# A change to a kernel

A Trainium2 kernel in raw Bass. Each change is traced through the code before it is run; then its result is given, and at the end why.

## The inputs

From the reference program:

~~~python
kernel_name = 'mk_early_fusion_d1_tok_img1024_r4_aae693'
~~~

The reference program's inputs, by name, type and shape:

~~~text
x: float32 [64, 3, 96, 96]
txt: float32 [64, 77, 256]
L0_tok_W: float32 [256, 768]
L0_tok_b: float32 [256]
L0_tok_cls_token: float32 [1, 1, 256]
L0_tok_pos_enc: float32 [1, 37, 256]
L0_attn_W_in: float32 [256, 1024]
L0_attn_conv_w: float32 [512, 4]
L0_attn_conv_b: float32 [512]
L0_attn_W_x: float32 [512, 48]
L0_attn_W_dt: float32 [16, 512]
L0_attn_b_dt: float32 [512]
L0_attn_A_log: float32 [512, 16]
L0_attn_D: float32 [512]
L0_attn_W_out: float32 [512, 256]
L0_ffn_index_b: int32 [512]
L0_ffn_index_t: int32 [512]
L0_ffn_sw1: float32 [128, 256]
L0_ffn_sb1: float32 [128]
L0_ffn_sw2: float32 [128, 256]
L0_ffn_sb2: float32 [128]
L0_ffn_sw3: float32 [256, 128]
L0_ffn_sb3: float32 [256]
L0_ffn_s_ln_g: float32 [128]
L0_ffn_s_ln_b: float32 [128]
L0_ffn_sg_w: float32 [1, 256]
L0_ffn_sg_b: float32 [1]
L0_ffn_eg_w: float32 [8, 256]
L0_ffn_eg_b: float32 [8]
L0_ffn_exp_bias: float32 [8]
L0_ffn_ew1: float32 [8, 128, 256]
L0_ffn_eb1: float32 [8, 128]
L0_ffn_ew2: float32 [8, 128, 256]
L0_ffn_eb2: float32 [8, 128]
L0_ffn_ew3: float32 [8, 256, 128]
L0_ffn_eb3: float32 [8, 256]
L0_ffn_sel_ln_g: float32 [128]
L0_ffn_sel_ln_b: float32 [128]
~~~

## The kernel

This version passes the check below. Parts that the changes do not touch are left out, as marked.

~~~python
from contextlib import ExitStack
import concourse.bass as bass
from concourse import mybir
ALU = mybir.AluOpType
ACT = mybir.ActivationFunctionType
AX = mybir.AxisListType
F32 = mybir.dt.float32
I32 = mybir.dt.int32
P = 128
EPS = 1e-5
BIG = 1e30
A_TOP = -1e-26
ON_POOL = (1, 4, 6, 9, 13)
def fusion_kernel(nc, x_patches, txt_t, tok_w, tok_b, cls_t, pos_t, w_in, conv_w, conv_b, w_x, w_dt, b_dt,
                  a_log, d_skip, w_out, index_b, index_t, sw1, sb1, sw2, sb2, sw3, sb3, s_ln_g, s_ln_b,
                  gate_w, sg_b, eg_b, exp_bias, ew1, eb1, ew2, eb2, ew3, eb3, sel_ln_g, sel_ln_b, out):
    GROUPS, _, FK, IMG2 = x_patches.shape
    SEQ = 2
    IMG = IMG2 // SEQ
    TXT = txt_t.shape[-1]
    T = 1 + IMG + TXT
    TOK = SEQ * T
    DM = out.shape[2]
    DC = DM // P
    DI = d_skip.shape[0] * d_skip.shape[1]
    CH = DI // P
    NQ = 4
    DQ = P // NQ
# ... lines 29 to 33 left out
    TAPS = conv_w.shape[2]
    PAD = TAPS - 1
    R = w_dt.shape[0]
    H = sw3.shape[0]
    BATCH = GROUPS * SEQ
    ROWS = BATCH * T
    XRING, SLOTS, HRING = 8, 2, 4
# ... lines 41 to 43 left out
    E = gate_w.shape[2] - 1
# ... lines 45 to 53 left out
    with ExitStack() as whole:
        def sem(name):
            return whole.enter_context(nc.semaphore(name))
        def sb_in(stack, name, shape, dt=F32):
            return stack.enter_context(nc.sbuf_tensor(name, shape, dt))
        psum = whole.enter_context(nc.psum_tensor("psum", [P, 8, 512], F32))
# ... lines 60 to 70 left out
        with ExitStack() as ctx:
# ... lines 72 to 79 left out
            cb = sb("cb", [P, CH])
            conv_d = sb("conv_d", [P, CH, TAPS, P])
# ... lines 82 to 108 left out
            xs = sb("xs", [P, 2, CH, TOK])
            sz = sb("sz", [P, 2, CH, TOK])
# ... lines 111 to 126 left out
            gate = sb("gate", [P, SEQ, H])
# ... lines 128 to 167 left out
            a2 = in_delta[:, 0:2 * E * H].rearrange("p (m e h) -> p m e h", m=2, e=E)
            hg = in_delta[:, 2 * E * H:2 * E * H + MT * DM].rearrange("p (m d) -> p m d", m=MT)
            hot_t = in_delta[0:E, 2 * E * H + MT * DM:2 * E * H + MT * DM + MT * P].rearrange("e (m t) -> e m t", m=MT)
            in_u = u4[:].rearrange("p h j c t -> p (h j c t)")
            at = in_u[:, 0:2 * E * H].rearrange("p (m e h) -> p m e h", m=2, e=E)
            xm = in_u[:, 2 * E * H:2 * E * H + MT * DM].rearrange("p (m d) -> p m d", m=MT)
            in_ring = xr[:].rearrange("p k j t -> p (k j t)")
            a1 = in_ring[:, 0:MT * E * H].rearrange("p (m e h) -> p m e h", m=MT, e=E)
            zt = in_ring[:, MT * E * H:(MT + 2) * E * H].rearrange("p (m e t) -> p m e t", m=2, e=E)
            res = in_ring[:, (MT + 2) * E * H:(MT + 2) * E * H + MT * DM].rearrange("p (m d) -> p m d", m=MT)
# ... lines 178 to 182 left out
            flat = psum[:].rearrange("p b t -> p (b t)")
            YB, AB, BB, CB = 4, 5, 6, 7
            def slot(k):
                lo = (k % SLOTS) * 1024
                return flat[:, lo:lo + UNIT]
            def pair(bank):
                return psum[:, bank, 0:2 * TOK].rearrange("p (c t) -> p c t", c=2)
# ... lines 190 to 196 stand in the diff
            var_ps = psum[:, CB, 0:TOK]
# ... lines 198 to 203 stand in the diff
            conv_in = sem("conv_in")
            const_in = sem("const_in")
            const_pool = sem("const_pool")
# ... lines 207 to 225 left out
            hot_mm = sem("hot_mm")
            hot_ev = sem("hot_ev")
            h12_mm = sem("h12_mm")
# ... lines 229 to 235 stand in the diff
            eb3_mm = sem("eb3_mm")
            eb3_done = sem("eb3_done")
            hot_rs = sem("hot_rs")
# ... lines 239 to 266 left out
            xs_done = sem("xs_done")
            z_mm = sem("z_mm")
            sz_done = sem("sz_done")
# ... lines 270 to 280 left out
            delta_done = sem("delta_done")
# ... lines 282 to 292 left out
            h2_ev = sem("h2_ev")
# ... lines 294 to 297 left out
            lv2_done = sem("lv2_done")
            rs2_done = sem("rs2_done")
            x2t_mm = sem("x2t_mm")
# ... lines 301 to 306 stand in the diff
            mv3_done = sem("mv3_done")
            ve3_done = sem("ve3_done")
            rs3_done = sem("rs3_done")
            vt_mm = sem("vt_mm")
            vt_ev = sem("vt_ev")
# ... lines 312 to 315 left out
            conv_loads = [(win[:], w_in), (cw[:], conv_w), (cb[:], conv_b)]
            const_loads = [
                (wx[:], w_x), (wdt[32:32 + R, :], w_dt),
                (wdt[32 + R:33 + R, :], b_dt), (a_neg[:], a_log), (dsk[:], d_skip), (wout[:], w_out),
                (w12[:, :, 0:H], sw1), (w12[:, :, H:2 * H], sw2), (w3[:], sw3),
                (b12[:, 0:H], sb1.partition_broadcast(P)), (b12[:, H:2 * H], sb2.partition_broadcast(P)),
# ... lines 322 to 328 left out
            DVE_CONV = DVE_TOKENS + CH * TAPS
            CONST_DVE = DVE_CONV + 7 + CH
            def need(e, semaphore, value):
                if not isinstance(value, int) or value > 0:
                    e.wait_ge(semaphore, value)
            def runs(g):
                return not isinstance(g, int) or 0 <= g < GROUPS
# ... lines 336 to 356 left out
            with nc.Block() as block:
                @block.sync
                def _(sp):
# ... lines 360 to 390 left out
                    def body(i, r):
# ... lines 392 to 404 left out
                        if runs(i + 1):
                            for half in range(2):
                                sp.wait_ge(delta_done, 2 * i + 3 + half)
# ... lines 408 to 418 left out
                        if runs(i - 1):
                            sp.wait_ge(h2_ev, i)
# ... lines 421 to 442 left out
                    def expert_biases():
                        sp.wait_ge(conv_mm, 2 * GROUPS)
# ... lines 445 to 447 left out
                    sp.wait_ge(out_out, 16 * (GROUPS - 2))
                    for g in (GROUPS - 2, GROUPS - 1):
# ... lines 450 to 452 left out
                    sp.wait_ge(h2_out, 16 * GROUPS)
                    sp.wait_ge(out_out, 16 * GROUPS)
                @block.tensor
                def _(pe):
                    def project(p, bank, at):
                        for c in range(2):
                            for k in range(DC):
                                mm = pe.matmul(bank[:, c], win[:, k, at + c * P:at + (c + 1) * P], xh[:, p, k],
                                               start=(k == 0), stop=(k == DC - 1))
                        return mm
# ... lines 463 to 468 stand in the diff
                                               start=(k == 0), stop=(k == FK - 1))
                        mm.then_inc(tok_mm, 1)
                    def center(g, r):
                        pe.wait_ge(img_done, g + 1)
                        pe.wait_ge(txt_in, 16 * SEQ * (g + 1))
                        for c in range(DC):
                            for k in range(DC):
                                mm = pe.matmul(pair(CB)[:, c], (cent_d if c == k else neg_mean)[:], h0[:, r, k],
                                               start=(k == 0), stop=(k == DC - 1))
                        mm.then_inc(cent_mm, 1)
                    def var(g):
                        pe.wait_ge(sq_done, g + 1)
                        for k in range(DC):
                            mm = pe.matmul(var_ps, mean_w[:], sq[:, k], start=(k == 0), stop=(k == DC - 1))
                        mm.then_inc(var_mm, 1)
                    def proj_x(g, p, half):
                        if half == 0:
                            pe.wait_ge(xh_done, g + 1)
                        elif runs(g - 4):
                            pe.wait_ge(x2t_ev, g - 3)
                        else:
                            need(pe, delta_done, 2 * g)
# ... lines 491 to 518 stand in the diff
                            mm = pe.matmul(dbl_ps, wx[:, c], xs[:, p, c], start=(c == 0), stop=(c == CH - 1))
                        mm.then_inc(dbl_mm, 1)
                    def proj_delta(g):
# ... lines 522 to 531 stand in the diff
                                               dbl[32:33 + R, :], start=True, stop=True)
                            mm.then_inc(dt_mm, 1)
                        if isinstance(g, int) and g == 0:
                            fold_means()
                    def reduce_states(i, r, k):
                        c, n = k // NI, k % NI
                        y_ps = pair(YB)[:, c % 2]
                        if k % (2 * NI) == 0:
                            need(pe, y_done, CH // 2 * i + c // 2)
                        if n == 0:
                            pe.matmul(y_ps, skip_w[:, c], xs[:, r % 2, c], start=True, stop=False)
                        product_done(pe, i, k)
                        for j in range(J):
                            mm = pe.matmul(y_ps[j * DQ:(j + 1) * DQ], fold[:], xr[:, k % XRING, j],
                                           start=False, stop=(n == NI - 1))
                        mm.then_inc(red_mm, 1)
                    def out_proj(g, r):
                        pe.wait_ge(y_done, CH // 2 * (g + 1))
                        if runs(g + 2):
                            pe.wait_ge(delta_done, 2 * g + 5)
                        else:
                            pe.wait_ge(o_done, g - 1)
                        for s in range(SEQ):
# ... lines 555 to 557 left out
                            for c in range(CH):
                                mm = pe.matmul(h2_ps[:, s], y[:, r % 2, c, s * T:(s + 1) * T], wout[:, c],
                                               start=False, stop=(c == CH - 1))
                        mm.then_inc(h2_mm, 1)
                    def h2_turn(g):
# ... lines 563 to 572 stand in the diff
                        mm.then_inc(x2t_mm, 1)
                    def ffn_in(g):
                        pe.wait_ge(x2t_ev, g + 1)
                        if runs(g + 1):
                            pe.wait_ge(h2_ev, g + 2)
                        else:
                            pe.wait_ge(o_done, g)
                        for s in range(SEQ):
                            for k in range(DC):
                                pe.matmul(f12_ps[:, s], x2t[:, k, s], w12[:, k], start=(k == 0), stop=False)
                            mm = pe.matmul(f12_ps[:, s], ones[0:1, 0:T], b12[0:1], start=False, stop=True)
# ... lines 584 to 594 stand in the diff
                    def body(i, r):
                        p = r % 2
                        for k in range(UNITS):
                            if runs(i):
# ... lines 599 to 606 left out
                                ffn_out(i - 3)
                            if k == 3 and runs(i + 1):
                                proj_delta(i + 1)
                            if k == 7 and runs(i + 2):
# ... lines 611 to 623 stand in the diff
                            if k == 12 and runs(i + 1):
# ... lines 625 to 633 stand in the diff
                        tokens(0)
                        pe.wait_ge(const_dve, DVE_TOKENS)
                        center(0, 0)
                        var(0)
# ... lines 638 to 643 left out
                    def fold_means():
                        pe.wait_ge(const_in, CONST_IN)
                        pe.wait_ge(const_dve, CONST_DVE)
                        for o in range(DC):
                            for k in range(DC):
                                pe.matmul(psum[:, 0, o * 2 * H:(o + 1) * 2 * H], (cent_d if o == k else neg_mean)[:], w12[:, k],
                                          start=(k == 0), stop=(k == DC - 1))
                        pe.matmul(psum[:, 1, 0:DM], cent_h, gw3, start=True, stop=True)
                        pe.matmul(psum[:, 1, DM:2 * DM], lnb_row, w3[:], start=True, stop=True).then_inc(const_pe, 1)
                    over_steps(pe, body, first)
                    ga, gz = GROUPS - 2, GROUPS - 1
                    def turn_rows(m):
# ... lines 656 to 658 left out
                        for k in range(DC):
                            mm = pe.transpose(psum[:, YB, k * P:(k + 1) * P], xm[:, m, k * P:(k + 1) * P], ident[:])
                        mm.then_inc(xmt_mm, 1)
                    def gates(m):
# ... lines 663 to 665 left out
                        for k in range(DC):
                            mm = pe.matmul(psum[:, CB, m * (1 + E):(m + 1) * (1 + E)], xmt[:, k, m], gw[:, k],
                                           start=(k == 0), stop=(k == DC - 1))
                        mm.then_inc(gate_mm, 1)
                    def hidden(m, j):
                        if m >= 1:
                            pe.wait_ge(a_done, 2 * m - 1 + j)
                        for half in range(2):
                            for k in range(DC):
                                mm = pe.matmul(psum[:, 2 * j + half, :], xmt[:, k, m],
                                               (e1, e2)[j][:, k, half * 512:(half + 1) * 512],
                                               start=(k == 0), stop=(k == DC - 1))
                        mm.then_inc(h12_mm, 1)
                    def turn_hot():
                        pe.wait_ge(gate_step, GATE_STEPS)
                        for m in range(MT):
                            mm = pe.transpose(psum[0:E, CB, m * P:(m + 1) * P], hot[:, m], ident[:])
                        mm.then_inc(hot_mm, 1)
                    def bias_rows():
                        pe.wait_ge(pool_c, 4)
                        for x in range(E):
                            mm = pe.matmul(psum[0:E, CB, 0:DM], selb_e[:, x], e3[:, x], start=(x == 0), stop=(x == E - 1))
                        mm.then_inc(eb3_mm, 1)
                    def turn_out(m):
# ... lines 690 to 692 left out
                        else:
                            pe.wait_ge(o_done, GROUPS)
                        for x in range(E):
                            mm = pe.transpose(psum[:, 4 + x // 4, (x % 4) * P:(x % 4 + 1) * P], a1[:, m, x], ident[:])
                        mm.then_inc(zt_mm, 1)
                    def expert_out(m):
# ... lines 699 to 704 left out
                        for x in range(E):
                            mm = pe.matmul(psum[:, BB + m % 2, 0:DM], zt[:, m % 2, x], e3[:, x], start=False, stop=(x == E - 1))
                        mm.then_inc(e3_mm, 1)
# ... lines 708 to 735 left out
                def _(act):
                    def exps(i, p, k):
# ... lines 738 to 746 left out
                        else:
                            need(act, c_dve, N_DVE * step + ON_DVE.index(back) + 1)
                        for j in range(J):
                            ins = nc.scalar.activation(slot(k)[:, j * TOK:(j + 1) * TOK], delta4[:, c // 2, j, c % 2], ACT.Exp,
                                                       scale=a_neg[:, c, j, n:n + 1])
                        ins.then_inc(exp_done, 1)
                    def center_out(g, p):
                        act.wait_ge(cent_mm, g + 1)
                        need(act, z_mm, 2 * g - 2)
                        nc.scalar.activation(xh[:, p], pair(CB), ACT.Copy).then_inc(cent_done, 1)
                    def square(g):
                        nc.scalar.activation(sq[:], pair(CB), ACT.Square).then_inc(sq_done, 1)
                    def rstd_out(g):
                        act.wait_ge(var_mm, g + 1)
                        nc.scalar.activation(lnv[:], var_ps, ACT.Ln, bias=eps[:, 0:1]).then_inc(lnv_done, 1)
                        act.wait_ge(lnv_done, g + 1)
                        nc.scalar.activation(rstd_ps, lnv[:], ACT.Exp, scale=-0.5).then_inc(rstd_done, 1)
                    def x_out(g, half):
                        act.wait_ge(xi_mm, 2 * g + 1 + half)
                        need(act, conv_mm, 2 * g - 1 + half)
                        nc.scalar.activation(xi[:, 2 * half:2 * half + 2, :, PAD:],
                                             x_bank(half).rearrange("p c (s t) -> p c s t", s=SEQ), ACT.Copy).then_inc(xi_ev, 1)
                    def x_silu(g, p, half):
                        act.wait_ge(conv_mm, 2 * g + 1 + half)
# ... lines 771 to 782 stand in the diff
                        nc.scalar.activation(dbl[0:2 * NS + R, :], dbl_ps, ACT.Copy).then_inc(dbl_ev, 1)
                    def softplus_abs(g):
                        for half in range(2):
                            act.wait_ge(dt_mm, 2 * g + 1 + half)
                            need(act, delta_done, 2 * g)
                            nc.scalar.activation(soft[:, 2 * half:2 * half + 2], dt_bank(half), ACT.Abs).then_inc(abs_done, 1)
                    def softplus_exp(g):
                        act.wait_ge(abs_done, 2 * g + 2)
                        nc.scalar.activation(soft[:], soft[:], ACT.Exp, scale=-1.0).then_inc(spe_done, 1)
                    def softplus_ln(g):
                        act.wait_ge(spe_done, g + 1)
                        nc.scalar.activation(soft[:], soft[:], ACT.Ln, bias=1.0).then_inc(spl_done, 1)
                    def h2_copy(g):
                        act.wait_ge(h2_mm, g + 1)
                        need(act, h2_out, 16 * g)
                        need(act, h2b_done, g)
                        need(act, h2n_done, g)
                        need(act, st2_done, g)
                        nc.scalar.activation(h2[0:T], h2_ps, ACT.Copy).then_inc(h2_ev, 1)
                    def ln2_rstd(g):
                        act.wait_ge(mv2_done, g + 1)
                        nc.scalar.activation(lv2[0:T], mv2[0:T, :, 1], ACT.Ln, bias=eps[0:T, 0:1]).then_inc(lv2_done, 1)
                        act.wait_ge(lv2_done, g + 1)
                        nc.scalar.activation(rs2[0:T], lv2[0:T], ACT.Exp, scale=-0.5).then_inc(rs2_done, 1)
                    def h2_scale(g):
                        act.wait_ge(rs2_done, g + 1)
                        need(act, x2t_mm, g)
                        for s in range(SEQ):
                            ins = nc.scalar.activation(h2n[0:T, s], h2[0:T, s], ACT.Copy, scale=rs2[0:T, s:s + 1])
                        ins.then_inc(h2n_done, 1)
# ... lines 813 to 821 stand in the diff
                    def window(i, p):
                        if runs(i + 2):
# ... lines 824 to 831 stand in the diff
                            z_silu(i + 1, 1 - p, 1)
                        act.preload_act_table_set("natural_log_exp_and_others")
                    WINDOW = 15
                    def body(i, r):
                        p = r % 2
# ... lines 837 to 843 stand in the diff
                            if k == 5 and runs(i + 2):
                                center_out(i + 2, p)
                            if k == 6 and runs(i + 2):
                                square(i + 2)
                            if k == 6 and runs(i + 1):
                                softplus_abs(i + 1)
                            if k == 7 and runs(i + 1):
                                softplus_exp(i + 1)
# ... lines 852 to 867 stand in the diff
                                window(i, p)
                    def first():
                        act.preload_act_table_set("natural_log_exp_and_others")
# ... lines 871 to 874 left out
                        x_out(0, 0)
                        x_out(0, 1)
                        act.wait_ge(const_in, CONST_IN)
                        nc.scalar.activation(a_neg[:], a_neg[:], ACT.Exp).then_inc(const_act, 1)
# ... lines 879 to 885 left out
                    def expert_rstd(m):
                        act.wait_ge(lnm, 2 * m + 2)
                        nc.scalar.activation(mlv[:, m:m + 1], mmv[:, m, 1:2], ACT.Ln, bias=eps[:, 0:1]).then_inc(mlv_done, 1)
                        act.wait_ge(mlv_done, m + 1)
                        nc.scalar.activation(mrs[:, m:m + 1], mlv[:, m:m + 1], ACT.Exp, scale=-0.5).then_inc(mrs_done, 1)
                    def rows_copy(m):
                        act.wait_ge(xmt_mm, m + 1)
                        nc.scalar.activation(xmt[:, :, m], psum[:, YB, 0:DC * P].rearrange("p (k t) -> p k t", k=DC),
                                             ACT.Copy).then_inc(xmt_ev, 1)
                    def affine(m):
                        act.wait_ge(hot_rs, 4 * m + 4)
                        for x in range(E):
                            ins = nc.scalar.activation(a1[:, m, x], a1[:, m, x], ACT.Identity,
                                                       bias=ebs[:, m, x:x + 1], scale=ers[:, m, x:x + 1])
                        ins.then_inc(zn_done, 1)
                    def zt_copy(m):
                        act.wait_ge(zt_mm, m + 1)
                        if m >= 2:
# ... lines 904 to 914 stand in the diff
                    x2t_copy(gz)
                    for m in range(MT):
                        expert_rstd(m)
                    for m in range(MT):
                        rows_copy(m)
                    act.wait_ge(gate_step, 1)
# ... lines 921 to 937 stand in the diff
                            affine(m + 1)
                @block.vector
                def _(dve):
                    def scan(i, k):
# ... lines 942 to 945 left out
                        nc.vector.tensor_tensor_scan(x if k in ON_POOL else slot(k), slot(k), x, 0.0,
                                                     ALU.mult, ALU.add).then_inc(scan_done, 1)
                    def times_c(i, p, k):
# ... lines 949 to 953 left out
                        nc.vector.tensor_tensor(xr[:, k % XRING], slot(k).rearrange("p (j t) -> p j t", j=J),
                                                cbc[:, p, k % NI].unsqueeze(1).to_broadcast([P, J, TOK]),
                                                ALU.mult).then_inc(c_dve, 1)
                    def y_out(g, p, half):
                        dve.wait_ge(red_mm, UNITS * g + 2 * NI * (half + 1))
                        need(dve, h2_mm, g - 1)
                        nc.vector.tensor_tensor(y[:, p, 2 * half:2 * half + 2], pair(YB), sz[:, p, 2 * half:2 * half + 2],
                                                ALU.mult).then_inc(y_done, 1)
                    def image_tokens(g, r):
                        dve.wait_ge(tok_mm, g + 1)
                        nc.vector.tensor_tensor(
                            h0[:, r].rearrange("p c (s t) -> p c s t", s=SEQ)[:, :, :, 1:1 + IMG],
                            tok_ps.rearrange("p c (s t) -> p c s t", s=SEQ),
                            pos[:, :, 1:].unsqueeze(2).to_broadcast([P, DC, SEQ, IMG]), ALU.add).then_inc(img_done, 1)
                    def normalize(g, p):
                        dve.wait_ge(rstd_done, g + 1)
                        dve.wait_ge(cent_done, g + 1)
                        nc.vector.tensor_tensor(xh[:, p], xh[:, p], rstd_ps.unsqueeze(1).to_broadcast([P, DC, TOK]),
                                                ALU.mult).then_inc(xh_done, 1)
                    def delta_out(g):
                        dve.wait_ge(spl_done, g + 1)
                        for half in range(2):
                            need(dve, u_done, 2 * g)
                            need(dve, delta_in[half], 16 * NQ * g)
                            nc.vector.scalar_tensor_tensor(out=delta[:, 2 * half:2 * half + 2], in0=dt_bank(half), scalar=0.0,
                                                           in1=soft[:, 2 * half:2 * half + 2], op0=ALU.max,
                                                           op1=ALU.add).then_inc(delta_done, 1)
                        if isinstance(g, int) and g == 0:
                            means_out()
                    def ln2_stats(g):
                        dve.wait_ge(h2_ev, g + 1)
                        for s in range(SEQ):
                            ins = nc.vector.bn_stats(st2[0:T, s], h2[0:T, s])
                        ins.then_inc(st2_done, 1)
                    def ln2_ready(g):
                        dve.wait_ge(st2_done, g + 1)
                        need(dve, lv2_done, g)
                    def ln2_moments(g):
                        for s in range(SEQ):
# ... lines 993 to 998 stand in the diff
                    def ln3_stats(g):
                        dve.wait_ge(v_done, g + 1)
                        for s in range(SEQ):
                            ins = nc.vector.bn_stats(st3[0:T, s], vv[0:T, s])
                        ins.then_inc(st3_done, 1)
                    def ln3_ready(g):
                        dve.wait_ge(st3_done, g + 1)
                        need(dve, ve3_done, g)
                    def ln3_moments(g):
                        for s in range(SEQ):
                            ins = nc.vector.bn_aggr(mv3[0:T, s], st3[0:T, s])
                        ins.then_inc(mv3_done, 1)
                    def ffn_residual(g, p):
# ... lines 1012 to 1014 left out
                        for s in range(SEQ):
                            ins = nc.vector.scalar_tensor_tensor(out=ob[0:T, p, s], in0=f3_ps[:, s], scalar=rs3[0:T, s:s + 1],
                                                                 in1=ob[0:T, p, s], op0=ALU.mult, op1=ALU.add)
                        ins.then_inc(o_done, 1)
                    def body(i, r):
                        p = r % 2
                        q = 1 - p
                        for k in range(UNITS):
# ... lines 1023 to 1041 left out
                                ln3_moments(i - 3)
                            if k == 4 and runs(i - 3):
                                ffn_residual(i - 3, q)
                            if k == 11 and runs(i - 1):
# ... lines 1046 to 1054 stand in the diff
                        count[0] += 1
                        ins.then_inc(idx_step, 1)
                        dve.wait_ge(idx_step, count[0])
                    def rows():
                        dve.wait_ge(idx_in, 32)
                        index(nc.vector.tensor_copy(pos_f[:], raw[:]))
                        for j, size in ((0, BATCH), (1, T)):
                            index(nc.vector.tensor_scalar(tmp_f[:, j], pos_f[:, j], 0.0, float(size), ALU.is_lt, ALU.mult))
                            index(nc.vector.tensor_tensor(pos_f[:, j], pos_f[:, j], tmp_f[:, j], ALU.add))
                            index(nc.vector.tensor_scalar(tmp_f[:, j], pos_f[:, j], 0.0, float(size - 1), ALU.max, ALU.min))
                            index(nc.vector.tensor_tensor(ok_f[:, j], tmp_f[:, j], pos_f[:, j], ALU.is_equal))
                        index(nc.vector.scalar_tensor_tensor(out=row_f[:], in0=tmp_f[:, 0], scalar=float(T), in1=tmp_f[:, 1],
                                                             op0=ALU.mult, op1=ALU.add))
                        index(nc.vector.tensor_tensor(ok_f[:, 0], ok_f[:, 0], ok_f[:, 1], ALU.mult))
                        index(nc.vector.tensor_scalar(ok_f[:, 0], ok_f[:, 0], -float(2 * ROWS), float(2 * ROWS), ALU.mult, ALU.add))
                        index(nc.vector.tensor_tensor(to_f[:], row_f[:], ok_f[:, 0], ALU.add))
# ... lines 1071 to 1074 left out
                    def const(ins):
                        done[0] += 1
                        ins.then_inc(const_dve, 1)
# ... lines 1078 to 1120 left out
                    def means_out():
                        dve.wait_ge(const_pe, 1)
                        nc.vector.tensor_copy(w12[:], psum[:, 0, 0:2 * DM].rearrange("p (k h) -> p k h", k=DC)).then_inc(const_ev, 1)
                        nc.vector.tensor_copy(w3[:], psum[:, 1, 0:DM]).then_inc(const_ev, 1)
                        nc.vector.tensor_tensor(b3[:], psum[:, 1, DM:2 * DM], b3[:], ALU.add).then_inc(const_ev, 1)
# ... lines 1126 to 1131 left out
                    def expert_rows(m):
                        dve.wait_ge(mrs_done, m + 1)
                        nc.vector.tensor_scalar(xm[:, m], hg[:, m], mmv[:, m, 0:1], mrs[:, m:m + 1],
                                                ALU.subtract, ALU.mult).then_inc(xm_done, 1)
                    ga, gz = GROUPS - 2, GROUPS - 1
# ... lines 1137 to 1140 left out
                    nc.vector.tensor_tensor(eb3x, psum[0:E, CB, 0:DM], eb3r, ALU.add).then_inc(eb3_done, 1)
# ... lines 1142 to 1148 left out
                    def choose(ins):
                        steps[0] += 1
                        ins.then_inc(gate_step, 1)
# ... lines 1152 to 1157 left out
                    choose(nc.vector.tensor_scalar(sc[:], sc[:], 1.0, None, ALU.add))
                    choose(nc.vector.reciprocal(sc[:], sc[:]))
                    choose(nc.vector.tensor_tensor(biased[:], sc[:, :, 1:], xb[:].unsqueeze(1).to_broadcast([P, MT, E]), ALU.add))
# ... lines 1161 to 1163 left out
                    choose(nc.vector.tensor_tensor(hot[:], hot[:], prio[:].unsqueeze(1).to_broadcast([P, MT, E]), ALU.mult))
                    choose(nc.vector.tensor_reduce(best[:], hot[:], AX.X, ALU.max))
                    choose(nc.vector.tensor_tensor(hot[:], hot[:], best[:].unsqueeze(2).to_broadcast([P, MT, E]), ALU.is_equal))
                    choose(nc.vector.tensor_tensor(biased[:], hot[:], sc[:, :, 1:], ALU.mult))
                    choose(nc.vector.tensor_reduce(two[:, :, 1:2], biased[:], AX.X, ALU.add))
# ... lines 1169 to 1172 left out
                    choose(nc.vector.tensor_reduce(best[:], wts[:], AX.X, ALU.add))
                    choose(nc.vector.reciprocal(best[:], best[:]))
                    choose(nc.vector.tensor_tensor(wts[:], wts[:], best[:].unsqueeze(2).to_broadcast([P, MT, 2]), ALU.mult))
                    assert steps[0] == GATE_STEPS
                    def bias_of(m, j):
                        a, b = ((a1[:, m], eb1b), (a2[:, m % 2], eb2b))[j]
                        dve.wait_ge(h12_mm, 2 * m + j + 1)
                        nc.vector.tensor_tensor(a.rearrange("p (c e) h -> p c (e h)", c=2), psum[:, 2 * j:2 * j + 2, :],
                                                b.rearrange("p (c n) -> p c n", c=2), ALU.add).then_inc(a_done, 1)
# ... lines 1182 to 1192 stand in the diff
                            ins = nc.vector.bn_stats(est[:, m, x], a1[:, m, x])
                        ins.then_inc(est_step, 1)
                        dve.wait_ge(est_step, 3 * m + 1)
                        for x in range(E):
                            ins = nc.vector.bn_aggr(emv[:, m, x], est[:, m, x])
                        ins.then_inc(est_step, 1)
                        dve.wait_ge(est_step, 3 * m + 2)
                        nc.vector.tensor_scalar(eve[:, m], emv[:, m, :, 1], EPS, None, ALU.add).then_inc(est_step, 1)
                    def shared(m):
                        nc.vector.scalar_tensor_tensor(out=og[:, m], in0=og[:, m], scalar=wts[:, m, 0:1], in1=hg[:, m],
                                                       op0=ALU.mult, op1=ALU.add).then_inc(part_done, 1)
                    def combine(m):
                        dve.wait_ge(part_done, m + 1)
                        dve.wait_ge(e3_mm, m + 1)
                        nc.vector.scalar_tensor_tensor(out=res[:, m], in0=psum[:, BB + m % 2, 0:DM], scalar=wts[:, m, 1:2], in1=og[:, m],
                                                       op0=ALU.mult, op1=ALU.add).then_inc(res_done, 1)
                    bias_of(0, 0)
                    bias_of(0, 1)
                    ffn_gate(gz)
                    ln3_stats(gz)
                    ln3_ready(gz)
                    ln3_moments(gz)
# ... lines 1215 to 1229 left out
                def _(pool):
                    def dbu(i, p, k):
# ... lines 1232 to 1240 left out
                        nc.gpsimd.tensor_tensor(xr[:, k % XRING], u4[:, c // 2, :, c % 2],
                                                bbc[:, p, n].unsqueeze(1).to_broadcast([P, J, TOK]),
                                                ALU.mult).then_inc(dbu_done, 1)
                    def times_c(i, p, k):
# ... lines 1245 to 1247 left out
                        nc.gpsimd.tensor_tensor(xr[:, k % XRING], xr[:, k % XRING],
                                                cbc[:, p, k % NI].unsqueeze(1).to_broadcast([P, J, TOK]),
                                                ALU.mult).then_inc(c_pool, 1)
                    def u_out(g, p, half):
                        lo, hi = 2 * half, 2 * half + 2
                        pool.wait_ge(delta_done, 2 * g + 1 + half)
                        need(pool, u_in[half], 16 * NQ * g)
                        nc.gpsimd.tensor_tensor(u[:, lo:hi], delta[:, lo:hi], xs[:, p, lo:hi], ALU.mult).then_inc(u_done, 1)
                    def residual_bias(g, p):
                        pool.wait_ge(h2_ev, g + 1)
# ... lines 1258 to 1260 left out
                        nc.gpsimd.tensor_tensor(ob[0:T, p], h2[0:T], b3[0:T].unsqueeze(1).to_broadcast([T, SEQ, DM]),
                                                ALU.add).then_inc(h2b_done, 1)
                    def ln3_pow(g):
                        pool.wait_ge(mv3_done, g + 1)
                        nc.gpsimd.tensor_tensor(ve3[0:T], mv3[0:T, :, 1], eps[0:T], ALU.add).then_inc(ve3_done, 1)
# ... lines 1266 to 1304 left out
                    ga, gz = GROUPS - 2, GROUPS - 1
                    ln3_pow(ga)
                    pool.wait_ge(exp_done, UNITS * GROUPS)
                    pool.wait_ge(idx_step, IDX_STEPS)
                    pool.wait_ge(h2_out, 16 * GROUPS)
# ... lines 1310 to 1313 left out
                    def shared_rows():
                        pool.wait_ge(dbu_done, UNITS * GROUPS)
                        pool.wait_ge(out_out, 16 * GROUPS)
# ... lines 1317 to 1323 left out
                    def rstd_of(m):
# ... lines 1325 to 1328 left out
                        nc.gpsimd.tensor_tensor(ers[:, m], ers[:, m], hot[:, m], ALU.mult).then_inc(hot_rs, 1)
                        pool.wait_ge(hot_rs, 4 * m + 2)
                        nc.gpsimd.tensor_tensor(ebs[:, m], ers[:, m], emv[:, m, :, 0], ALU.mult).then_inc(hot_rs, 1)
                        pool.wait_ge(hot_rs, 4 * m + 3)
                        nc.gpsimd.tensor_scalar(ebs[:, m], ebs[:, m], -1.0, None, ALU.mult).then_inc(hot_rs, 1)
# ... lines 1334 to 1348 left out
def kernel(**inputs):
# ... lines 1350 to 1356 left out
    B, C, HW, _ = a["x"].shape
    PATCH, SEQ = 16, 2
    S = HW // PATCH
    G = B // SEQ
    DM = a["tok_W"].shape[0]
    R = a["attn_W_dt"].shape[0]
    E, H, _ = a["ffn_ew1"].shape
# ... lines 1364 to 1389 left out
    T = 1 + S * S + a["txt"].shape[1]
# ... lines 1391 to 1394 left out
~~~

## The check

Each version is built for the chip and then run in the instruction-level simulator with its race detector on. The run must end, and the outputs must be finite and agree with the reference within bounds. A version can fail by a data race, a semaphore race, a deadlock, NaN or inf, wrong values, a read of memory that it has not written, or a refusal by the build. The simulator fills memory that was never written with NaN and refuses most reads of bytes that still belong to an earlier tile. The race detector takes semaphore waits and drains, with what follows from them, as order. Queue order serves between TensorE's matmuls and transposes, except in the row-tile case below; on another engine it does not order a compute instruction's write after an earlier compute instruction's read, whatever the distance. It also counts as data races, when nothing orders them, two engines on one PSUM bank and 32-partition quadrant, reads included; two matmuls from different row tiles of one tiling mode into one bank and quadrant; and two Pool instructions in which different Q7 cores both read or both write the same 16 partitions, the cores being counted from each operand's start partition. A wait on an engine's compute instruction covers its earlier compute instructions. Most reads of SBUF or PSUM bytes last written under another tensor's name are refused, padding included.

## Change 1, to the kernel above

~~~diff
--- before.py
+++ after.py
@@ -190,7 +190,7 @@
             f3_ps = psum[0:T, AB, 0:SEQ * DM].rearrange("p (s d) -> p s d", s=SEQ)
             h2_ps = psum[0:T, AB, 0:SEQ * DM].rearrange("p (s d) -> p s d", s=SEQ)
             f12_ps = psum[0:T, AB, 0:SEQ * 2 * H].rearrange("p (s d) -> p s d", s=SEQ)
-            vt_ps = psum[:, AB, 0:TOK].rearrange("p (s t) -> p s t", s=SEQ)
+            vt_ps = psum[:, BB, 0:TOK].rearrange("p (s t) -> p s t", s=SEQ)
             dbl_ps = psum[0:2 * NS + R, BB, 0:TOK]
             x2t_ps = psum[:, BB, 0:DC * TOK].rearrange("p (c s t) -> p c s t", c=DC, s=SEQ)
             tok_ps = psum[:, CB, 0:DC * IMG2].rearrange("p (c t) -> p c t", c=DC)
@@ -198,6 +198,10 @@
             rstd_ps = psum[:, CB, TOK:2 * TOK]
             def x_bank(half):
                 return pair((CB, BB)[half])
+            def conv_bank(half):
+                return pair((CB, AB)[half])
+            def z_bank(half):
+                return pair((BB, CB)[half])
             def dt_bank(half):
                 return pair((AB, BB)[half])
             token_in = sem("token_in")
@@ -229,7 +233,6 @@
             a_done = sem("a_done")
             at_done = sem("at_done")
             shared_done = sem("shared_done")
-            gated_1 = sem("gated_1")
             ev_done = sem("ev_done")
             est_step = sem("est_step")
             zn_done = sem("zn_done")
@@ -301,6 +304,9 @@
             x2t_ev = sem("x2t_ev")
             f12_mm = sem("f12_mm")
             h2n_done = sem("h2n_done")
+            fe_done = sem("fe_done")
+            fl_done = sem("fl_done")
+            fs_done = sem("fs_done")
             gate_done = sem("gate_done")
             v_done = sem("v_done")
             st3_done = sem("st3_done")
@@ -463,6 +469,7 @@
                     def tokens(g):
                         pe.wait_ge(xp_in, 16 * (g + 1))
                         need(pe, xs_done, 2 * g)
+                        need(pe, sz_done, 2 * (g - 1))
                         for c in range(DC):
                             for k in range(FK):
                                 mm = pe.matmul(tok_ps[:, c], tokw[:, k, c * P:(c + 1) * P], xp[:, k],
@@ -491,28 +498,36 @@
                         project(p, x_bank(half), 2 * half * P).then_inc(xi_mm, 1)
                     def convolve(g, half):
                         pe.wait_ge(xi_ev, 2 * g + 1 + half)
-                        if half == 1:
-                            pe.wait_ge(xs_done, 2 * g + 1)
+                        if half == 1 and runs(g - 4):
+                            pe.wait_ge(v_done, g - 3)
+                        elif half == 1 and runs(g - 3):
+                            pe.wait_ge(h2_ev, g - 2)
+                        elif half == 1:
+                            need(pe, delta_done, 2 * g - 1)
                         for c in range(2):
                             at = 2 * half + c
                             for t in range(TAPS):
-                                mm = pe.matmul(pair(CB)[:, c].rearrange("p (s t) -> p s t", s=SEQ), conv_d[:, at, t],
+                                mm = pe.matmul(conv_bank(half)[:, c].rearrange("p (s t) -> p s t", s=SEQ), conv_d[:, at, t],
                                                xi[:, at, :, t:t + T], start=(t == 0), stop=(t == TAPS - 1))
                         mm.then_inc(conv_mm, 1)
                     def proj_z(g, p, half):
-                        if half == 1:
-                            pe.wait_ge(sz_done, 2 * g + 1)
+                        if half == 1 and runs(g + 1):
+                            pe.wait_ge(xs_done, 2 * g + 3)
+                        elif half == 1:
+                            pe.wait_ge(sz_done, 2 * g)
                         elif runs(g + 1):
                             pe.wait_ge(xi_ev, 2 * g + 4)
                         else:
                             pe.wait_ge(delta_done, 2 * g + 2)
-                        project(p, pair(BB), (CH + 2 * half) * P).then_inc(z_mm, 1)
+                        project(p, z_bank(half), (CH + 2 * half) * P).then_inc(z_mm, 1)
                     def proj_bcdt(g, p):
                         if isinstance(g, int) and g == 0:
                             pe.wait_ge(const_in, CONST_IN)
                         pe.wait_ge(xs_done, 2 * g + 2)
-                        if not isinstance(g, int) or g > 0:
-                            pe.wait_ge(sz_done, 2 * g)
+                        if runs(g - 4):
+                            pe.wait_ge(vt_ev, g - 3)
+                        elif g > 0:
+                            pe.wait_ge(sz_done, 2 * g - 1)
                         else:
                             pe.wait_ge(xi_ev, 2)
                         for c in range(CH):
@@ -522,10 +537,6 @@
                         pe.wait_ge(dbl_ev, g + 1)
                         if runs(g - 4):
                             pe.wait_ge(o_done, g - 3)
-                        elif runs(g - 3):
-                            pe.wait_ge(h2_ev, g - 2)
-                        else:
-                            need(pe, delta_done, 2 * g)
                         for half in range(2):
                             for c in range(2):
                                 mm = pe.matmul(dt_bank(half)[:, c], wdt[32:33 + R, (2 * half + c) * P:(2 * half + c + 1) * P],
@@ -563,10 +574,8 @@
                         pe.wait_ge(h2n_done, g + 1)
                         if runs(g + 3):
                             pe.wait_ge(delta_done, 2 * g + 8)
-                        elif runs(g + 2):
-                            pe.wait_ge(sz_done, 2 * GROUPS)
                         else:
-                            pe.wait_ge(x2t_ev, g)
+                            pe.wait_ge(vt_ev, g)
                         for k in range(DC):
                             for s in range(SEQ):
                                 mm = pe.transpose(x2t_ps[:, k, s], h2n[0:T, s, k * P:(k + 1) * P], ident[0:T, 0:T])
@@ -584,11 +593,15 @@
                         mm.then_inc(f12_mm, 1)
                     def v_turn(g):
                         pe.wait_ge(v_done, g + 1)
+                        if runs(g + 3):
+                            pe.wait_ge(sz_done, 2 * g + 7)
                         for s in range(SEQ):
                             mm = pe.transpose(vt_ps[:, s], vv[0:T, s], ident[0:T, 0:T])
                         mm.then_inc(vt_mm, 1)
                     def ffn_out(g):
                         pe.wait_ge(vt_ev, g + 1)
+                        if runs(g + 4):
+                            pe.wait_ge(xs_done, 2 * g + 10)
                         for s in range(SEQ):
                             mm = pe.matmul(f3_ps[:, s], vt[:, s], w3[:], start=True, stop=True)
                         mm.then_inc(f3_mm, 1)
@@ -611,13 +624,13 @@
                                 var(i + 2)
                             if k == 7 and runs(i - 1):
                                 out_proj(i - 1, (r - 1) % HRING)
-                            if k == 6 and runs(i - 2):
+                            if k == 5 and runs(i - 2):
                                 h2_turn(i - 2)
-                            if k == 9 and runs(i + 2):
+                            if k == 8 and runs(i + 2):
                                 proj_x(i + 2, p, 0)
-                            if k == 9 and runs(i + 2):
+                            if k == 8 and runs(i + 2):
                                 proj_x(i + 2, p, 1)
-                            if k == 11 and runs(i - 2):
+                            if k == 8 and runs(i - 2):
                                 ffn_in(i - 2)
                             if k == 11 and runs(i + 2):
                                 convolve(i + 2, 0)
@@ -625,9 +638,9 @@
                                 proj_z(i + 1, 1 - p, 0)
                             if k == 12 and runs(i + 2):
                                 convolve(i + 2, 1)
-                            if k == 12 and runs(i + 1):
+                            if k == 13 and runs(i + 1):
                                 proj_z(i + 1, 1 - p, 1)
-                            if k == 13 and runs(i - 2):
+                            if k == 15 and runs(i - 2):
                                 v_turn(i - 2)
                     def first():
                         pe.wait_ge(token_in, TOKEN_IN)
@@ -771,12 +784,12 @@
                         need(act, red_mm, UNITS * (g - 2) + (2 * half + 1) * NI + 1)
                         for c in range(2):
                             at = 2 * half + c
-                            ins = nc.scalar.activation(xs[:, p, at], pair(CB)[:, c], ACT.Silu, bias=cb[:, at:at + 1])
+                            ins = nc.scalar.activation(xs[:, p, at], conv_bank(half)[:, c], ACT.Silu, bias=cb[:, at:at + 1])
                         ins.then_inc(xs_done, 1)
                     def z_silu(g, p, half):
                         act.wait_ge(z_mm, 2 * g + 1 + half)
                         need(act, y_done, CH // 2 * (g - 2) + half + 1)
-                        nc.scalar.activation(sz[:, p, 2 * half:2 * half + 2], pair(BB), ACT.Silu).then_inc(sz_done, 1)
+                        nc.scalar.activation(sz[:, p, 2 * half:2 * half + 2], z_bank(half), ACT.Silu).then_inc(sz_done, 1)
                     def dbl_copy(g):
                         act.wait_ge(dbl_mm, g + 1)
                         need(act, bc_out, 16 * g)
@@ -813,9 +826,13 @@
                     def x2t_copy(g):
                         act.wait_ge(x2t_mm, g + 1)
                         nc.scalar.activation(x2t[:], x2t_ps, ACT.Copy).then_inc(x2t_ev, 1)
-                    def ffn_silu(g):
+                    def ffn_sigmoid(g):
                         act.wait_ge(f12_mm, g + 1)
-                        nc.scalar.activation(gate[0:T], f12_ps[:, :, 0:H], ACT.Silu).then_inc(gate_done, 1)
+                        nc.scalar.activation(gate[0:T], f12_ps[:, :, 0:H], ACT.Exp, scale=-1.0).then_inc(fe_done, 1)
+                        act.wait_ge(fe_done, g + 1)
+                        nc.scalar.activation(gate[0:T], gate[0:T], ACT.Ln, bias=1.0).then_inc(fl_done, 1)
+                        act.wait_ge(fl_done, g + 1)
+                        nc.scalar.activation(gate[0:T], gate[0:T], ACT.Exp, scale=-1.0).then_inc(fs_done, 1)
                     def vt_copy(g):
                         act.wait_ge(vt_mm, g + 1)
                         nc.scalar.activation(vt[:], vt_ps, ACT.Copy).then_inc(vt_ev, 1)
@@ -824,8 +841,6 @@
                             x_silu(i + 2, p, 0)
                         if runs(i + 1):
                             z_silu(i + 1, 1 - p, 0)
-                        if runs(i - 2):
-                            ffn_silu(i - 2)
                         if runs(i + 2):
                             x_silu(i + 2, p, 1)
                         if runs(i + 1):
@@ -837,7 +852,7 @@
                         for k in range(UNITS):
                             if runs(i):
                                 exps(i, p, k)
-                            if k == 3 and runs(i - 3):
+                            if k == 2 and runs(i - 3):
                                 vt_copy(i - 3)
                             if k == 4 and runs(i + 1):
                                 dbl_copy(i + 1)
@@ -852,16 +867,18 @@
                                 softplus_ln(i + 1)
                             if k == 9 and runs(i + 2):
                                 rstd_out(i + 2)
-                            if k == 12 and runs(i - 1):
+                            if k == 10 and runs(i - 1):
                                 h2_copy(i - 1)
                             if k == 13 and runs(i - 1):
                                 ln2_rstd(i - 1)
-                            if k == 11 and runs(i - 2):
+                            if k == 8 and runs(i - 2):
                                 x2t_copy(i - 2)
+                            if k == 11 and runs(i + 2):
+                                x_out(i + 2, 0)
                             if k == 12 and runs(i + 2):
-                                x_out(i + 2, 0)
-                            if k == 13 and runs(i + 2):
                                 x_out(i + 2, 1)
+                            if k == 12 and runs(i - 2):
+                                ffn_sigmoid(i - 2)
                             if k == 14 and runs(i - 1):
                                 h2_scale(i - 1)
                             if k == WINDOW:
@@ -904,11 +921,11 @@
                             act.wait_ge(e3_mm, m - 1)
                         nc.scalar.activation(zt[:, m % 2].rearrange("p (a e) t -> p a (e t)", a=2), psum[:, 4:6, :],
                                              ACT.Copy, scale=selg[:, 0:1]).then_inc(zt_ev, 1)
-                    def gate_tanh(m):
+                    def gate_silu(m):
                         act.wait_ge(a_done, 2 * m + 1)
                         if m >= 2:
-                            act.wait_ge(gated_1, m - 1)
-                        nc.scalar.activation(at[:, m % 2], a1[:, m], ACT.Tanh, scale=0.5).then_inc(at_done, 1)
+                            act.wait_ge(ev_done, m - 1)
+                        nc.scalar.activation(at[:, m % 2], a1[:, m], ACT.Silu).then_inc(at_done, 1)
                     ga, gz = GROUPS - 2, GROUPS - 1
                     act.preload_act_table_set("natural_log_exp_and_others")
                     vt_copy(ga)
@@ -921,17 +938,17 @@
                     nc.scalar.activation(sc[:], sc[:], ACT.Exp, scale=-1.0).then_inc(gate_act, 1)
                     act.wait_ge(gate_step, GATE_STEPS - 3)
                     nc.scalar.activation(wts[:], two[:], ACT.Exp).then_inc(gate_act, 1)
-                    gate_tanh(0)
-                    ffn_silu(gz)
+                    ffn_sigmoid(gz)
+                    gate_silu(0)
                     act.wait_ge(hot_mm, 1)
                     nc.scalar.activation(hot_t.rearrange("p m t -> p (m t)"), psum[0:E, CB, :], ACT.Copy).then_inc(hot_ev, 1)
                     vt_copy(gz)
-                    gate_tanh(1)
+                    gate_silu(1)
                     affine(0)
-                    gate_tanh(2)
+                    gate_silu(2)
                     zt_copy(0)
                     affine(1)
-                    gate_tanh(3)
+                    gate_silu(3)
                     for m in range(1, MT):
                         zt_copy(m)
                         if m + 1 < MT:
@@ -993,6 +1010,8 @@
                             ins = nc.vector.bn_aggr(mv2[0:T, s], st2[0:T, s])
                         ins.then_inc(mv2_done, 1)
                     def ffn_gate(g):
+                        dve.wait_ge(fs_done, g + 1)
+                        nc.vector.tensor_tensor(gate[0:T], gate[0:T], f12_ps[:, :, 0:H], ALU.mult).then_inc(gate_done, 1)
                         dve.wait_ge(gate_done, g + 1)
                         need(dve, vt_mm, g)
                         nc.vector.tensor_tensor(vv[0:T], gate[0:T], f12_ps[:, :, H:], ALU.mult).then_inc(v_done, 1)
@@ -1046,9 +1065,9 @@
                                 ln2_stats(i - 1)
                             if k == 12 and runs(i - 1):
                                 ln2_moments(i - 1)
+                            if k == 12 and runs(i - 2):
+                                ffn_gate(i - 2)
                             if k == 13 and runs(i - 2):
-                                ffn_gate(i - 2)
-                            if k == 14 and runs(i - 2):
                                 ln3_stats(i - 2)
                     count = [0]
                     def index(ins):
@@ -1182,11 +1201,7 @@
                     def gated(m):
                         dve.wait_ge(at_done, m + 1)
                         dve.wait_ge(a_done, 2 * m + 2)
-                        nc.vector.scalar_tensor_tensor(out=a1[:, m], in0=at[:, m % 2], scalar=1.0, in1=a1[:, m],
-                                                       op0=ALU.add, op1=ALU.mult).then_inc(gated_1, 1)
-                        dve.wait_ge(gated_1, m + 1)
-                        nc.vector.scalar_tensor_tensor(out=a1[:, m], in0=a1[:, m], scalar=0.5, in1=a2[:, m % 2],
-                                                       op0=ALU.mult, op1=ALU.mult).then_inc(ev_done, 1)
+                        nc.vector.tensor_tensor(a1[:, m], at[:, m % 2], a2[:, m % 2], ALU.mult).then_inc(ev_done, 1)
                     def stats(m):
                         dve.wait_ge(ev_done, m + 1)
                         for x in range(E):
~~~

### Trace

1. Hunks in order.
- `vt_ps` moves from AB (5) to BB (6).
- New `conv_bank` = (CB, AB) and `z_bank` = (BB, CB).
- `gated_1` goes; `fe_done`, `fl_done`, `fs_done` come.
- `tokens` gains an `sz_done` wait. `convolve`, `proj_z`, `proj_bcdt`, `proj_delta`, `h2_turn`, `v_turn` and `ffn_out` get new waits.
- PE steps: h2_turn 6→5, proj_x 9→8, ffn_in 11→8, proj_z(1) 12→13, v_turn 13→15.
- ACT: silus read the new banks. FFN silu becomes Exp/Ln/Exp at k=12. vt_copy 3→2, h2_copy 12→10, x2t_copy 11→8, x_out at 11 and 12.
- The tail uses `gate_silu` instead of tanh. DVE's `ffn_gate` gets an extra multiply and moves to k=12, ln3_stats to 13. `gated` is one multiply.

2. Bank AB in a middle step i. Users in order: f3(i-3), dt half 0 of i+1, h2(i-1), f12(i-2), conv half 1 of i+2. Before f3, AB held conv half 1 of i+1. `ffn_out(i-3)` waits `xs_done, 2*g+10` = 2i+4, both silus of i+1. `proj_delta(i+1)` waits `o_done` i-2, so f3 is read. `out_proj(i-1)` waits delta_done 2g+5 = 2i+3, half 0 of i+1. `ffn_in` waits h2_ev i, covering h2(i-1). `convolve(i+2,1)` waits v_done g-3 = i-1, covering f12(i-2).

3. AB at the start. convolve(0,1) follows nothing on AB. convolve(1,1) needs delta_done 1, half 0 of group 0. convolve(2,1) needs 3. convolve(3,1) takes h2_ev 1, and no f12 exists yet. convolve(4,1) takes v_done 1. In proj_delta for g<4 the removed waits leave only dbl_ev, but the earlier `proj_bcdt` waits xs_done 2g+2, which covers conv half 1 of g. AB stays ordered.

4. Bank BB, middle step: dbl(i+1), dt half 1, x2t(i-2), x half 1 of i+2, z half 0 of i+1, vt(i-2). `v_turn` waits sz_done 2(i-2)+7 = 2i+3, z half 0 of i+1. The next `proj_bcdt` (g=i+1) waits vt_ev g-3 = i-2, which is vt(i-3). dt half 1 follows dbl_ev. x2t follows delta_done 2i+4. x half 1 follows x2t_ev i-1. z half 0 follows xi_ev 2i+6. For g=1..3, sz_done 2g-1 is z half 0 of g-1, with no vt outstanding. `elif g > 0` is reached only when runs(g-4) is false, so g is an int.

5. Bank CB: tokens/center/var, x half 0, conv half 0, z half 1. proj_z(i+1,1) waits xs_done 2i+5, silu half 0 of i+2. The next `tokens(g)` waits sz_done 2(g-1). With g=i+2 that is 2i+2, z half 1 of i, the previous tenant. The call line is left out; the existing xs_done 2g fits the same g. convolve half 0 waits xi_ev 2g+1.

6. Last steps. At i=GROUPS-2, proj_z(GROUPS-1,1) waits sz_done 2g; conv half 0 of g was read before proj_bcdt(g). v_turn(GROUPS-4) waits sz_done 2·GROUPS-1. At i=GROUPS-1, h2_turn waits vt_ev g, freeing BB from vt(GROUPS-4). In the tail h2_turn(gz) waits vt_ev gz, and ACT issues `vt_copy(ga)` before `x2t_copy(gz)`.

7. Does expert_out(0), writing BB, meet vt(gz)? turn_out's `else: pe.wait_ge(o_done, GROUPS)` follows the final residual, hence ffn_out(gz), hence vt_ev GROUPS. zt needs turn_out first. The call order is left out, but this dependence orders the expert matmuls; the bias matmul's own waits are not visible.

8. Circular wait at k=8? ACT issues exps(8), then x2t_copy waits for h2_turn, which waits delta_done of i+1. softplus_abs is at k=6, exp and ln both at k=7 (line 852 continues the k=7 branch), so ACT has supplied its share. DVE's `delta_out` position is in left-out lines. At DVE k=9 scan(9) would need exps(9) behind x2t_copy. Likewise center must sit before h2_turn's k=5 on PE. Neither is shown as faulty.

9. ffn_in at PE k=8 waits h2_ev, ACT k=10. ACT needs exps(9), exps(10), var and out_proj, the latter two issued at PE k=7. Pool's dbu(9) and dbu(10) need ring entries 1 and 2 reduced, already issued. proj_x waits for normalize, fed by ACT k=9. No PE item after k=8 is needed.

10. PE k=12: convolve(i+2,1) needs v_done from DVE k=12, which needs fs_done from ACT k=12, which needs f12_mm from PE k=8. ACT's x_out(1) needs xi_mm, also k=8. Closed. PE k=13 waits for x_silu half 0 in the window at ACT 15; it needs red_mm 16i+5, passed. ACT steps 13 and 14 need mv2_done (DVE 12) and x2t_mm (PE 5). dbu(14), dbu(15) need reductions 6 and 7. x_silu half 1 needs reduction 12, issued before or at PE k=13. v_turn at 15 then needs z_silu half 0. No cycle.

11. `gate` hazards. ACT rewrites it for g+1 after f12_mm g+2. PE's `v_turn(g)` waited v_done g+1 before issuing ffn_in(g+1), so DVE's reads are ordered. Inside ffn_sigmoid each in-place instruction waits for its predecessor. DVE waits fs_done, multiplies, waits gate_done, multiplies by the other half. Each has one PSUM input and an SBUF output, which the Trainium skill's PSUM page permits. ACT is out of AB by fs_done. exp(-ln(1+exp(-x)))·x is silu(x). `vv` still waits vt_mm, and ln3_ready's st3_done ordered its previous DVE read.

12. x2t_copy over x2t: x2t_mm covers the earlier ffn_in(i-3). vt_copy: vt_mm covers the earlier ffn_out. h2_copy retains h2_out, h2b, h2n and st2 waits, so being earlier removes no guard.

13. Experts: silu(a1)·a2 equals (tanh(a1/2)+1)·a1·0.5·a2. `at[:, m % 2]` is rewritten for m≥2 after ev_done m-1, the read by gated(m-2). gated waits at_done, so overwriting a1 follows ACT's read; `stats` waits ev_done. All printed gated_1 users are gone. Moving ffn_sigmoid(gz) before gate_silu(0) makes it wait on f12_mm; hidden(0, ·) and ffn_in need no at_done, so no visible cycle.

14. Weighing: the riskiest new access is conv half 1 in AB, closed by `pe.wait_ge(v_done, g - 3)` and by ffn_out's `xs_done, 2*g + 10`. The remaining risk is a deadlock through the unseen placement of delta_out or center. No printed line shows a fault, so the forecast is that the version should pass.

Verdict before the run: it passes the check (chance of passing: 80 in 100).

### Result

The version passed the check.

## Why change 1 passed

A near version failed with a data race:

~~~text
PsumBankConflict: PSUM bank conflict (core 0): PE WRITE(psum) and the earlier Activation READ(psum) both use PSUM bank 6, partitions 0-31, and nothing orders them: the earlier instruction is Activation instruction #2908 and engine PE is only synchronized with Activation instructions through #2907.
Prior Instruction I-5698 : ACT Activation wait:S[vt_mm]>=31 out=[dt.float32@vt_set:[[228, 128], [1, 228]]] in=[dt.float32@psum_set+3072:[[4096, 128], [1, 228]], 0, 1, 0] func=ActivationFunctionType.Copy  update:S[vt_ev]++1
[cut]
~~~

From that version to this one:

~~~diff
--- before.py
+++ after.py
@@ -575,8 +575,6 @@
                         if runs(g + 3):
                             pe.wait_ge(delta_done, 2 * g + 8)
-                        elif runs(g + 2):
-                            pe.wait_ge(sz_done, 2 * GROUPS)
                         else:
-                            pe.wait_ge(x2t_ev, g)
+                            pe.wait_ge(vt_ev, g)
                         for k in range(DC):
                             for s in range(SEQ):
~~~

`vt_ps` moved from AB to BB, the bank that also holds `x2t_ps`. The weak point is the last `h2_turn(gz)`. No later group's `delta_done` exists there, and the previous tenant of bank 6 is the v transpose of `ga`.

The near version kept `pe.wait_ge(x2t_ev, g)`. That wait covers ACT's work only through the earlier x2t copy, which the ACT queue issues before `vt_copy(ga)`. Its message names an ACT read at `psum_set+3072`, and 3072 / 512 is bank 6. The read carries `wait:S[vt_mm]>=31` and increments `vt_ev`, so it is the 31st v copy. That is `vt_copy(ga)` if GROUPS is 32, a value not printed. The PE write is not named; it is likely a transpose of `h2_turn(gz)`. PE was synchronized through #2907, one short of the copy #2908, likely by way of `h2n_done`.

This version waits `pe.wait_ge(vt_ev, g)`. With g = gz it covers the v copy of `ga`. Where `runs(g + 3)` holds, `delta_done` 2g+8 does the work.

In the kernel before the change, `vt_ps` lay in AB, so `x2t_ev` did not have to cover it. The deciding rule, one bank and quadrant never shared by two engines unordered, comes from the check, the message and the PSUM skill page.

On a chip. No chip run of this version is shown, and a pass in the simulator leaves that open.

The trace in hindsight. The forecast was right. Step 6 decided it: "In the tail h2_turn(gz) waits vt_ev gz" is the wait that the near version lacks, and the recount agrees, since `vt_ev` at gz covers the copy of `ga`. Step 1 is false in one detail: it lists `proj_delta` among the functions that get new waits, but the diff only removes waits there, as step 3 says. Step 14 ranked AB as the riskiest place, while the near version's run broke in BB. Steps 5, 7, 8 and 10 rested partly on left-out lines: the call of `tokens`, the waits of the expert bias matmul, the place of `delta_out`, and the lag of the reductions. The pass settles the deadlock doubt of steps 8 and 14 and the bank doubt of step 7 for the simulator.

To carry over. When a PSUM view moves to another bank, recheck each wait that guards the next writer of that bank, the tail after the last group included, and confirm that it covers the moved view's reader and not only the old tenant's.
